# First batch tile's pair-product stage split into a low and a high half, with startup reordered and the low-pair moves issued earlier

A Trainium2 kernel in raw Bass, reviewed for correctness before it was run.

## The reference

~~~python
import numpy as np
import jax
import jax.numpy as jnp
def _softmax(x, axis=-1):
    return jax.nn.softmax(x, axis=axis)
def _gelu(x):
    return jax.nn.gelu(x, approximate=True)
def _silu(x):
    return jax.nn.silu(x)
def _sigmoid(x):
    return jax.nn.sigmoid(x)
def _layernorm(x, axis=-1, eps=1e-05):
    m = jnp.mean(x, axis=axis, keepdims=True)
    v = jnp.var(x, axis=axis, keepdims=True)
    return (x - m) / jnp.sqrt(v + eps)
def _scatter_add(tgt, idx, src, axis=0):
    return tgt.at[idx].add(src)
def _segment_sum(src, seg, n):
    return jax.ops.segment_sum(src, seg, n)
kernel_name = 'mk_rec_standalone_d1_rec_r8_3181fa'
def setup_inputs(seed: int=0):
    np.random.seed(seed)
    _w = jnp.asarray
    def _rec_inputs():
        import jax
        import jax.numpy as jnp
        _rk = jax.random.key(seed)
        r_dense = -0.00338568 + 1.0005 * jax.random.normal(jax.random.fold_in(_rk, 1), (512, 13), jnp.float32)
        r_sparse = jnp.stack([jax.random.randint(jax.random.fold_in(jax.random.fold_in(_rk, 2), 0), (512,), 2, 12500, jnp.int32), jax.random.randint(jax.random.fold_in(jax.random.fold_in(_rk, 2), 1), (512,), 1, 99999, jnp.int32), jax.random.randint(jax.random.fold_in(jax.random.fold_in(_rk, 2), 2), (512,), 0, 12500, jnp.int32), jax.random.randint(jax.random.fold_in(jax.random.fold_in(_rk, 2), 3), (512,), 5, 12500, jnp.int32), jax.random.randint(jax.random.fold_in(jax.random.fold_in(_rk, 2), 4), (512,), 20, 99993, jnp.int32), jax.random.randint(jax.random.fold_in(jax.random.fold_in(_rk, 2), 5), (512,), 0, 99993, jnp.int32), jax.random.randint(jax.random.fold_in(jax.random.fold_in(_rk, 2), 6), (512,), 2, 99999, jnp.int32), jax.random.randint(jax.random.fold_in(jax.random.fold_in(_rk, 2), 7), (512,), 2, 99995, jnp.int32), jax.random.randint(jax.random.fold_in(jax.random.fold_in(_rk, 2), 8), (512,), 0, 99999, jnp.int32), jax.random.randint(jax.random.fold_in(jax.random.fold_in(_rk, 2), 9), (512,), 2, 99986, jnp.int32), jax.random.randint(jax.random.fold_in(jax.random.fold_in(_rk, 2), 10), (512,), 4, 99999, jnp.int32), jax.random.randint(jax.random.fold_in(jax.random.fold_in(_rk, 2), 11), (512,), 15, 99999, jnp.int32), jax.random.randint(jax.random.fold_in(jax.random.fold_in(_rk, 2), 12), (512,), 0, 99989, jnp.int32), jax.random.randint(jax.random.fold_in(jax.random.fold_in(_rk, 2), 13), (512,), 5, 99990, jnp.int32), jax.random.randint(jax.random.fold_in(jax.random.fold_in(_rk, 2), 14), (512,), 2, 99996, jnp.int32), jax.random.randint(jax.random.fold_in(jax.random.fold_in(_rk, 2), 15), (512,), 3, 99994, jnp.int32), jax.random.randint(jax.random.fold_in(jax.random.fold_in(_rk, 2), 16), (512,), 0, 99998, jnp.int32), jax.random.randint(jax.random.fold_in(jax.random.fold_in(_rk, 2), 17), (512,), 13, 99998, jnp.int32), jax.random.randint(jax.random.fold_in(jax.random.fold_in(_rk, 2), 18), (512,), 10, 12498, jnp.int32), jax.random.randint(jax.random.fold_in(jax.random.fold_in(_rk, 2), 19), (512,), 0, 99999, jnp.int32), jax.random.randint(jax.random.fold_in(jax.random.fold_in(_rk, 2), 20), (512,), 0, 99995, jnp.int32), jax.random.randint(jax.random.fold_in(jax.random.fold_in(_rk, 2), 21), (512,), 1, 99998, jnp.int32), jax.random.randint(jax.random.fold_in(jax.random.fold_in(_rk, 2), 22), (512,), 1, 99997, jnp.int32), jax.random.randint(jax.random.fold_in(jax.random.fold_in(_rk, 2), 23), (512,), 2, 99989, jnp.int32), jax.random.randint(jax.random.fold_in(jax.random.fold_in(_rk, 2), 24), (512,), 6, 12500, jnp.int32), jax.random.randint(jax.random.fold_in(jax.random.fold_in(_rk, 2), 25), (512,), 2, 99995, jnp.int32)], axis=1)
        return (r_dense, r_sparse)
    r_dense, r_sparse = _rec_inputs()
    def _L0_rec_setup():
        import jax, jax.numpy as jnp
        import numpy as np
        B = 2048
        NUM_DENSE = 13
        NUM_SPARSE = 26
        VOCAB = 12500
        DIM = 128
        BOTTOM = [512, 256, 128]
        TOP = [1024, 1024, 512, 256, 1]
        NUM_FEAT = 1 + NUM_SPARSE
        _TRIU = np.triu_indices(NUM_FEAT, k=1)
        def _linear_params(key, dims):
            Ws, bs = ([], [])
            for i, (din, dout) in enumerate(zip(dims[:-1], dims[1:])):
                k = jax.random.fold_in(key, i)
                Ws.append(jax.random.normal(k, (din, dout), dtype=jnp.float32) * (1.0 / np.sqrt(din)))
                bs.append(jnp.zeros((dout,), dtype=jnp.float32))
            return (Ws, bs)
        def _mlp(x, Ws, bs):
            for W, b in zip(Ws, bs):
                x = jax.nn.relu(x @ W + b)
            return x
        key = jax.random.key(seed)
        k_dense, k_sparse, k_emb, k_bot, k_top = jax.random.split(key, 5)
        dense = jax.random.normal(k_dense, (B, NUM_DENSE), dtype=jnp.float32)
        sparse = jax.random.randint(k_sparse, (B, NUM_SPARSE), 0, VOCAB, dtype=jnp.int64)
        emb_tables = jax.random.normal(k_emb, (NUM_SPARSE, VOCAB, DIM), dtype=jnp.float32) * 0.01
        bWs, bbs = _linear_params(k_bot, [NUM_DENSE] + BOTTOM)
        inter_dim = NUM_FEAT * (NUM_FEAT - 1) // 2 + BOTTOM[-1]
        tWs, tbs = _linear_params(k_top, [inter_dim] + TOP)
        return {'dense': dense, 'sparse': sparse, 'emb_tables': emb_tables, 'bw0': bWs[0], 'bb0': bbs[0], 'bw1': bWs[1], 'bb1': bbs[1], 'bw2': bWs[2], 'bb2': bbs[2], 'tw0': tWs[0], 'tb0': tbs[0], 'tw1': tWs[1], 'tb1': tbs[1], 'tw2': tWs[2], 'tb2': tbs[2], 'tw3': tWs[3], 'tb3': tbs[3], 'tw4': tWs[4], 'tb4': tbs[4]}
    _L0_rec_all = _L0_rec_setup()
    _L0_rec_in = {k: v for k, v in _L0_rec_all.items() if k in ('emb_tables', 'bw0', 'bb0', 'bw1', 'bb1', 'bw2', 'bb2', 'tw0', 'tb0', 'tw1', 'tb1', 'tw2', 'tb2', 'tw3', 'tb3', 'tw4', 'tb4')}
    del _L0_rec_all
    return {'r_dense': r_dense, 'r_sparse': r_sparse, 'L0_rec_emb_tables': _L0_rec_in['emb_tables'], 'L0_rec_bw0': _L0_rec_in['bw0'], 'L0_rec_bb0': _L0_rec_in['bb0'], 'L0_rec_bw1': _L0_rec_in['bw1'], 'L0_rec_bb1': _L0_rec_in['bb1'], 'L0_rec_bw2': _L0_rec_in['bw2'], 'L0_rec_bb2': _L0_rec_in['bb2'], 'L0_rec_tw0': _L0_rec_in['tw0'], 'L0_rec_tb0': _L0_rec_in['tb0'], 'L0_rec_tw1': _L0_rec_in['tw1'], 'L0_rec_tb1': _L0_rec_in['tb1'], 'L0_rec_tw2': _L0_rec_in['tw2'], 'L0_rec_tb2': _L0_rec_in['tb2'], 'L0_rec_tw3': _L0_rec_in['tw3'], 'L0_rec_tb3': _L0_rec_in['tb3'], 'L0_rec_tw4': _L0_rec_in['tw4'], 'L0_rec_tb4': _L0_rec_in['tb4']}
def reference(r_dense, r_sparse, L0_rec_emb_tables, L0_rec_bw0, L0_rec_bb0, L0_rec_bw1, L0_rec_bb1, L0_rec_bw2, L0_rec_bb2, L0_rec_tw0, L0_rec_tb0, L0_rec_tw1, L0_rec_tb1, L0_rec_tw2, L0_rec_tb2, L0_rec_tw3, L0_rec_tb3, L0_rec_tw4, L0_rec_tb4):
    import jax
    import jax.numpy as jnp
    def _L0_rec_ref(dense, sparse, emb_tables, bw0, bb0, bw1, bb1, bw2, bb2, tw0, tb0, tw1, tb1, tw2, tb2, tw3, tb3, tw4, tb4):
        import jax, jax.numpy as jnp
        import numpy as np
        B = 2048
        NUM_DENSE = 13
        NUM_SPARSE = 26
        VOCAB = 12500
        DIM = 128
        BOTTOM = [512, 256, 128]
        TOP = [1024, 1024, 512, 256, 1]
        NUM_FEAT = 1 + NUM_SPARSE
        _TRIU = np.triu_indices(NUM_FEAT, k=1)
        def _linear_params(key, dims):
            Ws, bs = ([], [])
            for i, (din, dout) in enumerate(zip(dims[:-1], dims[1:])):
                k = jax.random.fold_in(key, i)
                Ws.append(jax.random.normal(k, (din, dout), dtype=jnp.float32) * (1.0 / np.sqrt(din)))
                bs.append(jnp.zeros((dout,), dtype=jnp.float32))
            return (Ws, bs)
        def _mlp(x, Ws, bs):
            for W, b in zip(Ws, bs):
                x = jax.nn.relu(x @ W + b)
            return x
        dense_out = _mlp(dense, [bw0, bw1, bw2], [bb0, bb1, bb2])
        sparse_embeds = emb_tables[jnp.arange(NUM_SPARSE)[None, :], sparse]
        features = jnp.concatenate([dense_out[:, None, :], sparse_embeds], axis=1)
        inter = jnp.einsum('bnd,bmd->bnm', features, features)
        interacted = inter[:, _TRIU[0], _TRIU[1]]
        concat = jnp.concatenate([dense_out, interacted], axis=-1)
        out = _mlp(concat, [tw0, tw1, tw2, tw3, tw4], [tb0, tb1, tb2, tb3, tb4])
        return out.squeeze(-1)
    y = _L0_rec_ref(r_dense, r_sparse, L0_rec_emb_tables, L0_rec_bw0, L0_rec_bb0, L0_rec_bw1, L0_rec_bb1, L0_rec_bw2, L0_rec_bb2, L0_rec_tw0, L0_rec_tb0, L0_rec_tw1, L0_rec_tb1, L0_rec_tw2, L0_rec_tb2, L0_rec_tw3, L0_rec_tb3, L0_rec_tw4, L0_rec_tb4)
    return y
_drawn_inputs = setup_inputs
def setup_inputs(seed=0):
    import zlib
    import numpy as np
    out = dict(_drawn_inputs(seed))
    spreads = {'L0_rec_bb0': (0.0, 0.1),
     'L0_rec_bb1': (0.0, 0.1),
     'L0_rec_bb2': (0.0, 0.1),
     'L0_rec_tb0': (0.0, 0.1),
     'L0_rec_tb1': (0.0, 0.1),
     'L0_rec_tb2': (0.0, 0.1),
     'L0_rec_tb3': (0.0, 0.1)}
    factors = {}
    for name, (base, spread) in spreads.items():
        noise = np.random.default_rng([zlib.crc32(name.encode()), seed]).standard_normal(out[name].shape)
        drawn = base * np.exp(spread * noise) if base else spread * noise
        out[name] = jnp.asarray(drawn.astype(out[name].dtype))
    for name, factor in factors.items():
        out[name] = (out[name] * factor).astype(out[name].dtype)
    return out
~~~

## The kernel before

This version passed the check below.

~~~python
from contextlib import ExitStack
import numpy as np
import concourse.bass as bass
from concourse import mybir
P = 128
TILES = 4
NUM_SPARSE = 26
NUM_DENSE = 13
VOCAB = 12500
DIM = 128
NB = 8
BOTTOM = [512, 256, 128]
TOP = [1024, 1024, 512, 256, 1]
BANK = 512
F32 = mybir.dt.float32
F32R = mybir.dt.float32r
I32 = mybir.dt.int32
ALU = mybir.AluOpType
ACT = mybir.ActivationFunctionType
FEATURES = 1 + NUM_SPARSE
SLOTS = 32
HIGH = 15
SETS_T = 3
LOW_ROWS = [14, 11, 8, 5]
LOW_J = [12, 9, 6, 3]
LAST_SLOT, LAST_ROWS = 16, 2
NLOW = HIGH - 1
GROUPS = P // 4
GCHUNK = 8
CHUNKS = GROUPS // GCHUNK
GROWS = 3 * SLOTS + FEATURES
GCOLS = 4 * NUM_SPARSE
PARTS = [1, 2, 2]
RING = 24
RAW = 5
FJOBS = -(-NUM_SPARSE // 4)
C_BB0, C_BB1, C_BB2, C_TB0, C_TB1, C_TB2, C_TB3, C_TW4, C_TB4 = 0, 4, 6, 7, 15, 23, 27, 29, 31
NCOLS = 32
PIECES = 16
FIRST_PIECE = [0, 4, 12, 16]
def stages():
    order = [("BT",), ("B0", 0), ("W", 0), ("B0", 1), ("W", 1), ("B0", 2), ("W", 2), ("B0", 3), ("W", 3),
             ("F", 0, 0), ("W", 4), ("W", 5), ("B1", 0), ("F", 0, 1), ("W", 6), ("W", 7), ("F", 0, 2), ("W", 8),
             ("W", 9), ("B1", 1), ("F", 0, 3), ("W", 10), ("F", 0, 4), ("B2",), ("W", 11), ("F", 0, 5), ("D", 0),
             ("F", 0, 6), ("W", 12), ("G", 0, 0), ("W", 13), ("G", 0, 1), ("G", 0, 2), ("G", 0, 3), ("F", 1, 0),
             ("F", 1, 1), ("W", 14), ("X", 0), ("W", 15)]
    for k in range(TILES):
        def m(layer, n, part=0):
            return ("M", k, layer, n, part)
        def a(layer, half):
            return ("A", k, layer, half)
        f = [("F", k + 1, j) for j in range(FJOBS)] + [("D", k + 1)]
        g = [("G", k + 1, c) for c in range(CHUNKS)]
        a2, m3, m4 = ("A", k - 1, 2, 0), ("M3", k - 1), ("M4", k - 1)
        if k == 0:
            order += [m(0, 0), f[2], a(0, 0), m(0, 1), a(0, 1), m(1, 0, 0), f[3], m(1, 0, 1), f[4],
                      a(1, 0), m(1, 1, 0), f[5], m(1, 1, 1), f[6], f[7], g[0], a(1, 1), g[1], g[2], g[3],
                      m(2, 0, 0), m(2, 0, 1), ("X", k + 1)]
        elif k + 1 < TILES:
            order += [m(0, 0), f[0], f[1], a(0, 0), m(0, 1), f[2], a2, a(0, 1), m(1, 0, 0), f[3], f[4], m(1, 0, 1),
                      f[5], f[6], f[7], m(1, 1, 0), a(1, 0), g[0], g[1], g[2], g[3], m(1, 1, 1), m3, a(1, 1),
                      m(2, 0, 0), m4, m(2, 0, 1), ("X", k + 1)]
        else:
            order += [m(0, 0), a2, a(0, 0), m(0, 1), m3, a(0, 1), m(1, 0, 0), m4, m(1, 0, 1), m(1, 1, 0), a(1, 0),
                      m(1, 1, 1), a(1, 1), m(2, 0, 0), m(2, 0, 1), a(2, 0), ("M3", k), ("M4", k)]
    return order
ORDER = stages()
T_KINDS = ("F", "A", "M3", "M4")
T_JOB = {s: n for n, s in enumerate(s for s in ORDER if s[0] in T_KINDS)}
O_JOB = {s[:4]: n for n, s in enumerate(s for s in ORDER if s[0] == "M" and s[4] == 0)}
H_JOB = {s: n for n, s in enumerate(s for s in ORDER if s[0] == "A")}
S_JOB = {s: n for n, s in enumerate(s for s in ORDER if s[0] == "A" and s[2] < 2)}
T_STAGE = {n: s for s, n in T_JOB.items()}
def f_put(s):
    n = T_JOB[s]
    return n % 2, sum(T_STAGE[m][0] == "F" for m in range(n % 2, n + 1, 2))
def in_features(j):
    return range(4 * j, min(4 * j + 4, NUM_SPARSE))
def dlrm(nc, tables, sparse, dense, cols, bw0, bw1, bw2, tw0, tw1, tw2, tw3, out):
    with ExitStack() as ctx:
        def sb(name, shape, dt, where=None):
            return (where or ctx).enter_context(nc.sbuf_tensor(name, shape, dt))
        def sem(name):
            return ctx.enter_context(nc.semaphore(name))
        ident = sb("ident", [P, P], F32)
        vec = sb("vec", [P, NCOLS], F32)
        sp_idx = sb("sp_idx", [P, TILES * NUM_SPARSE], I32)
        base = sb("base", [P, TILES * NUM_SPARSE], I32)
        wrap = sb("wrap", [P, TILES * NUM_SPARSE], F32)
        rows = sb("rows", [P, TILES * NUM_SPARSE], I32)
        out_row = sb("out_row", [1, P * TILES], F32)
        h4 = sb("h4", [P, 2, P], F32)
        w3 = sb("w3", [P, 4, TOP[3]], F32)
        emb = sb("emb", [P, RING, DIM], F32)
        FT = sb("FT", [P, P, SLOTS], F32)
        D = sb("D", [P, BANK], F32)
        Dhi = sb("Dhi", [P, BANK], F32R)
        Dlo = sb("Dlo", [P, BANK], F32R)
        X = sb("X", [P, SETS_T, P], F32)
        Xhi = sb("Xhi", [P, SETS_T, P], F32R)
        Xlo = sb("Xlo", [P, SETS_T, P], F32R)
        low = sb("low", [NLOW, NLOW, P], F32)
        z2 = sb("z2", [P, BANK], F32)
        with ExitStack() as early:
            raw = sb("raw", [P, RAW, 1024], F32, early)
        z = sb("z", [P, 1024], F32)
        hhi = [sb(f"hhi{n}", [P, 8, P], F32R) for n in range(2)]
        hlo = [sb(f"hlo{n}", [P, 8, P], F32R) for n in range(2)]
        whi = [sb(f"whi{n}", [P, 4 * (1, 2)[n], 1024], F32R) for n in range(2)]
        wlo = [sb(f"wlo{n}", [P, 4 * (1, 2)[n], 1024], F32R) for n in range(2)]
        with ExitStack() as early:
            dn = sb("dn", [P, TILES, NUM_DENSE], F32, early)
            xT = sb("xT", [NUM_DENSE, BANK], F32, early)
            b0 = sb("b0", [NUM_DENSE, BOTTOM[0]], F32, early)
            b1 = sb("b1", [P, 4, BOTTOM[1]], F32, early)
            b2 = sb("b2", [P, 2, BOTTOM[2]], F32, early)
            g1 = sb("g1", [P, 4, BANK], F32, early)
            g2 = sb("g2", [P, 2, BANK], F32, early)
        whi.append(sb("whi2", [P, 4, 1024], F32R))
        wlo.append(sb("wlo2", [P, 4, 1024], F32R))
        psT = [ctx.enter_context(nc.psum_tensor(f"psT{n}", [P, BANK], F32)) for n in range(2)]
        psG = [ctx.enter_context(nc.psum_tensor(f"psG{n}", [P, 2, BANK], F32)) for n in range(2)]
        psO = [ctx.enter_context(nc.psum_tensor(f"psO{n}", [P, BANK], F32)) for n in range(2)]
        idx_loaded = sem("idx_loaded")
        dense_loaded = sem("dense_loaded")
        vec_loaded = sem("vec_loaded")
        bw_loaded = [sem(f"bw{n}_loaded") for n in range(3)]
        w3_loaded = sem("w3_loaded")
        raw_loaded = [sem(f"raw{n}_loaded") for n in range(RAW)]
        base_made = sem("base_made")
        ident_made = sem("ident_made")
        idx_step = sem("idx_step")
        pads_zero = sem("pads_zero")
        gathered = [sem(f"gathered{n}") for n in range(RING)]
        w_hi_made = sem("w_hi_made")
        w_lo_made = sem("w_lo_made")
        bottom_product = sem("bottom_product")
        bottom_out = sem("bottom_out")
        d_hi_made = sem("d_hi_made")
        d_split = sem("d_split")
        t_full = [sem(f"t_full{n}") for n in range(2)]
        t_put = [sem(f"t_put{n}") for n in range(2)]
        ft0_put = sem("ft0_put")
        g_full = sem("g_full")
        low_taken_dve = sem("low_taken_dve")
        low_taken_act = sem("low_taken_act")
        g_taken_dve = sem("g_taken_dve")
        g_taken_act = sem("g_taken_act")
        low_moved = sem("low_moved")
        x_hi_made = sem("x_hi_made")
        x_split = sem("x_split")
        o_full = [sem(f"o_full{n}") for n in range(2)]
        z_put = sem("z_put")
        h_put = sem("h_put")
        h_hi_made = sem("h_hi_made")
        h_split = sem("h_split")
        h4_put = sem("h4_put")
        row_put = sem("row_put")
        stored = sem("stored")
        w_src = [
            tw0.rearrange("(t p) n -> p t n", p=P),
            tw1.rearrange("(t p) n -> p t n", p=P),
            tw2.rearrange("(u v p) n -> p u v n", p=P, v=2),
        ]
        def piece(p):
            layer = 0 if p < 4 else 1 if p < 12 else 2
            return layer, p - FIRST_PIECE[layer]
        def t_wait_full(eng, s):
            n = T_JOB[s]
            eng.wait_ge(t_full[n % 2], n // 2 + 1)
        def o_wait_full(eng, s):
            n = O_JOB[s[:4]]
            eng.wait_ge(o_full[n % 2], n // 2 + 1)
        block = ctx.enter_context(nc.Block())
        @block.sync
        def _(sp):
            sp.dma_start(sp_idx[:, :], sparse.rearrange("(p k) f -> p (k f)", k=TILES)).then_inc(idx_loaded, 16)
            sp.dma_start(b0[:, :], bw0).then_inc(bw_loaded[0], 16)
            sp.dma_start(b1[:, :, :], bw1.rearrange("(t p) n -> p t n", p=P)).then_inc(bw_loaded[1], 16)
            sp.dma_start(b2[:, :, :], bw2.rearrange("(t p) n -> p t n", p=P)).then_inc(bw_loaded[2], 16)
            for p in range(PIECES):
                if p >= RAW:
                    sp.wait_ge(w_lo_made, p - RAW + 1)
                layer, t = piece(p)
                if p == FIRST_PIECE[2]:
                    sp.wait_ge(gathered[NUM_SPARSE - 3], 16)
                dst = raw[:, p % RAW, :]
                if layer == 2:
                    dst = dst.rearrange("p (v n) -> p v n", v=2)
                sp.dma_start(dst, w_src[layer][:, t]).then_inc(raw_loaded[p % RAW], 16)
            sp.dma_start(w3[:, :, :], tw3.rearrange("(t p) n -> p t n", p=P)).then_inc(w3_loaded, 16)
            for k in range(TILES):
                sp.wait_ge(low_taken_dve, CHUNKS * (k + 1))
                sp.wait_ge(low_taken_act, CHUNKS * (k + 1))
                for q in range(4):
                    r = LOW_ROWS[q]
                    sp.dma_start(X[32 * q + 32 - r:32 * q + 32, :, :],
                                 low[0:r, LOW_J[q] - 1:LOW_J[q] - 1 + SETS_T, :]).then_inc(low_moved, 16)
                sp.wait_ge(g_taken_dve, CHUNKS * (k + 1))
                sp.wait_ge(g_taken_act, CHUNKS * (k + 1))
                sp.dma_start(X[LAST_SLOT:LAST_SLOT + LAST_ROWS, 0:2, :],
                             low[0:LAST_ROWS, 0:2, :]).then_inc(low_moved, 16)
            sp.wait_ge(row_put, TILES)
            sp.dma_start(out.rearrange("(a n) -> a n", a=1), out_row[:, :]).then_inc(stored, 16)
            sp.wait_ge(stored, 16)
        @block.gpsimd
        def _(pool):
            nc.gpsimd.iota(base[:, :], pattern=[[0, TILES], [VOCAB, NUM_SPARSE]], base=0,
                           channel_multiplier=0).then_inc(base_made, 1)
            nc.gpsimd.memset(ident[:, :], 0.0).then_inc(ident_made, 1)
            pool.wait_ge(ident_made, 1)
            nc.gpsimd.affine_select(out=ident[:, :], in_=ident[:, :], compare_op=ALU.not_equal, fill=1.0, base=0,
                                    pattern=[[-1, P]], channel_multiplier=1).then_inc(ident_made, 1)
            pool.wait_ge(idx_step, 4)
            for n in range(TILES * NUM_SPARSE):
                if n >= RING:
                    k, f = divmod(n - RING, NUM_SPARSE)
                    t_wait_full(pool, ("F", k, f // 4))
                nc.gpsimd.indirect_dma_start(
                    out=emb[:, n % RING, :], out_offset=None, in_=tables,
                    in_offset=bass.IndirectOffsetOnAxis(ap=rows[:, n:n + 1], axis=0),
                ).then_inc(gathered[n % RING], 16)
        @block.tensor
        def _(pe):
            def t_bank(s):
                n = T_JOB[s]
                if n >= 2:
                    before = T_STAGE[n - 2]
                    if before[0] == "F":
                        bank, count = f_put(before)
                        pe.wait_ge(t_put[bank], count)
                    elif before[0] == "A":
                        pe.wait_ge(h_put, 2 * (H_JOB[before] + 1))
                    elif before[0] == "M3":
                        pe.wait_ge(h4_put, before[1] + 1)
                    else:
                        pe.wait_ge(row_put, before[1] + 1)
                return psT[n % 2], t_full[n % 2]
            def features(s):
                ps, full = t_bank(s)
                for a, f in enumerate(in_features(s[2])):
                    n = s[1] * NUM_SPARSE + f
                    pe.wait_ge(gathered[n % RING], 16 * (n // RING + 1))
                    last = nc.tensor.transpose(ps[:, P * a:P * a + P], emb[:, n % RING, :], ident[:, :])
                last.then_inc(full, 1)
            def gram(k, c):
                m = k * CHUNKS + c
                if c == 0:
                    for bank, count in sorted(dict(f_put(("F", k, j)) for j in range(FJOBS)).items()):
                        pe.wait_ge(t_put[bank], count)
                    pe.wait_ge(ft0_put, k + 1)
                if m >= 2:
                    pe.wait_ge(g_taken_dve, m - 1)
                    pe.wait_ge(g_taken_act, m - 1)
                for g in range(GCHUNK):
                    b = 4 * (GCHUNK * c + g)
                    last = nc.tensor.matmul(
                        psG[m % 2][0:GROWS, g // 4, GCOLS * (g % 4):GCOLS * (g % 4) + GCOLS],
                        FT[:, b:b + 4, :].rearrange("p b f -> p (b f)")[:, 0:GROWS], FT[:, b:b + 4, 1:1 + NUM_SPARSE], start=True, stop=True)
                last.then_inc(g_full, 1)
            def product(s):
                _, k, layer, n, part = s
                j = O_JOB[s[:4]]
                if j >= 2 and part == 0:
                    pe.wait_ge(z_put, j - 1)
                kt = PARTS[layer] * 4
                for t in range(4 * part, 4 * part + 4):
                    if layer == 0:
                        hi, lo = ((Dhi[:, P * k:P * k + P], Dlo[:, P * k:P * k + P]) if t == 0 else
                                  (Xhi[:, t - 1, :], Xlo[:, t - 1, :]))
                        pe.wait_ge(*((d_split, 1) if t == 0 else (x_split, k + 1)))
                    else:
                        hi, lo = hhi[layer - 1][:, t, :], hlo[layer - 1][:, t, :]
                        if t % 4 == 0:
                            pe.wait_ge(h_split, S_JOB[("A", k, layer - 1, t // 4)] + 1)
                    if layer < 2:
                        w = [x[layer][:, t, BANK * n:BANK * n + BANK] for x in (whi, wlo)]
                        pe.wait_ge(w_lo_made, FIRST_PIECE[layer] + t + 1)
                    else:
                        w = [x[2][:, t // 2, BANK * (t % 2):BANK * (t % 2) + BANK] for x in (whi, wlo)]
                        pe.wait_ge(w_lo_made, FIRST_PIECE[2] + t // 2 + 1)
                    for i, (a, b) in enumerate(((hi, w[0]), (hi, w[1]), (lo, w[0]))):
                        last = nc.tensor.matmul(psO[j % 2][:, :], a, b, start=(t == 0 and i == 0),
                                                stop=(t == kt - 1 and i == 2))
                if t == kt - 1:
                    last.then_inc(o_full[j % 2], 1)
            def turn(s):
                _, k, layer, half = s
                pe.wait_ge(z_put, O_JOB["M", k, layer, half] + 1)
                ps, full = t_bank(s)
                src = z2 if layer == 2 else z
                for a in range(4):
                    at = BANK * half + P * a
                    last = nc.tensor.transpose(ps[:, P * a:P * a + P], src[:, at:at + P], ident[:, :])
                last.then_inc(full, 1)
            for s in ORDER:
                if s[0] == "BT":
                    pe.wait_ge(ident_made, 2)
                    pe.wait_ge(dense_loaded, 16)
                    for k in range(TILES):
                        last = nc.tensor.transpose(psO[0][0:NUM_DENSE, P * k:P * k + P], dn[:, k, :], ident[:, :])
                    last.then_inc(bottom_product, 1)
                elif s[0] == "B0":
                    pe.wait_ge(bottom_out, 1)
                    pe.wait_ge(bw_loaded[0], 16)
                    nc.tensor.matmul(psG[s[1] // 2][:, s[1] % 2, :], b0[:, P * s[1]:P * s[1] + P], xT[:, :],
                                     start=True, stop=True).then_inc(bottom_product, 1)
                elif s[0] == "B1":
                    pe.wait_ge(bw_loaded[1], 16)
                    for t in range(4):
                        pe.wait_ge(bottom_out, 2 + t)
                        last = nc.tensor.matmul(psO[s[1]][:, :], b1[:, t, P * s[1]:P * s[1] + P], g1[:, t, :],
                                                start=(t == 0), stop=(t == 3))
                    last.then_inc(bottom_product, 1)
                elif s[0] == "B2":
                    pe.wait_ge(bw_loaded[2], 16)
                    for t in range(2):
                        pe.wait_ge(bottom_out, 6 + t)
                        last = nc.tensor.matmul(psG[0][:, 0, :], b2[:, t, :], g2[:, t, :],
                                                start=(t == 0), stop=(t == 1))
                    last.then_inc(bottom_product, 1)
                elif s[0] == "F":
                    features(s)
                elif s[0] == "G":
                    gram(s[1], s[2])
                elif s[0] == "M":
                    product(s)
                elif s[0] == "A":
                    turn(s)
                elif s[0] == "M3":
                    ps, full = t_bank(s)
                    pe.wait_ge(w3_loaded, 16)
                    pe.wait_ge(h_put, 2 * (H_JOB["A", s[1], 2, 0] + 1))
                    for m in range(2):
                        for t in range(4):
                            last = nc.tensor.matmul(ps[:, P * m:P * m + P], w3[:, t, P * m:P * m + P],
                                                    z2[:, P * t:P * t + P], start=(t == 0), stop=(t == 3))
                    last.then_inc(full, 1)
                elif s[0] == "M4":
                    ps, full = t_bank(s)
                    pe.wait_ge(h4_put, s[1] + 1)
                    for t in range(2):
                        last = nc.tensor.matmul(ps[0:1, 0:P], vec[:, C_TW4 + t:C_TW4 + t + 1], h4[:, t, :],
                                                start=(t == 0), stop=(t == 1))
                    last.then_inc(full, 1)
        def put_features(copy, eng, s):
            t_wait_full(eng, s)
            n = T_JOB[s]
            fs = in_features(s[2])
            return copy(FT[:, :, 1 + fs[0]:1 + fs[0] + len(fs)],
                        psT[n % 2][:, 0:P * len(fs)].rearrange("p (f b) -> p b f", f=len(fs))).then_inc(t_put[n % 2], 1)
        def take_pairs(copy, eng, k, c, batches, taken):
            m = k * CHUNKS + c
            eng.wait_ge(g_full, m + 1)
            def pairs(b):
                return psG[m % 2][:, :, 0:4 * GCOLS].rearrange("p u (g c j) -> p j u g c", g=4, c=4)[:, :, :, :, b]
            def at(dst, b):
                return dst[:, :, 4 * GCHUNK * c + b:4 * GCHUNK * (c + 1):4].rearrange("p j (u g) -> p j u g", u=2)
            for b in batches:
                last = copy(at(low, b), pairs(b)[32 * b:32 * b + NLOW, 0:NLOW])
            last.then_inc(taken[0], 1)
            for b in batches:
                for q in range(4):
                    r, j = SLOTS - LOW_ROWS[q], HIGH - 1 + SETS_T * q
                    last = copy(at(X[32 * q:32 * q + r], b), pairs(b)[32 * b:32 * b + r, j:j + SETS_T])
            last.then_inc(taken[1], 1)
        @block.vector
        def _(dve):
            nc.vector.memset(FT[:, :, 1 + NUM_SPARSE:SLOTS], 0.0).then_inc(pads_zero, 1)
            dve.wait_ge(idx_loaded, 16)
            nc.vector.tensor_scalar(wrap[:, :], sp_idx[:, :], 0.0, float(VOCAB), ALU.is_lt,
                                    ALU.mult).then_inc(idx_step, 1)
            dve.wait_ge(idx_step, 1)
            nc.vector.tensor_tensor(wrap[:, :], wrap[:, :], sp_idx[:, :], ALU.add).then_inc(idx_step, 1)
            dve.wait_ge(idx_step, 2)
            nc.vector.tensor_scalar(wrap[:, :], wrap[:, :], 0.0, float(VOCAB - 1), ALU.max,
                                    ALU.min).then_inc(idx_step, 1)
            dve.wait_ge(idx_step, 3)
            dve.wait_ge(base_made, 1)
            nc.vector.tensor_tensor(rows[:, :], wrap[:, :], base[:, :], ALU.add).then_inc(idx_step, 1)
            dve.wait_ge(vec_loaded, 16)
            for s in ORDER:
                if s[0] == "W":
                    layer, t = piece(s[1])
                    dve.wait_ge(w_hi_made, s[1] + 1)
                    if layer == 2:
                        dve.wait_ge(bottom_product, 8)
                    nc.vector.tensor_tensor(wlo[layer][:, t, :], raw[:, s[1] % RAW, :],
                                            whi[layer][:, t, :].bitcast(F32), ALU.subtract).then_inc(w_lo_made, 1)
                elif s[0] == "B2":
                    dve.wait_ge(bottom_out, 8)
                    nc.vector.tensor_copy(Dhi[:, :], D[:, :]).then_inc(d_hi_made, 1)
                    dve.wait_ge(d_hi_made, 1)
                    nc.vector.tensor_tensor(Dlo[:, :], D[:, :], Dhi[:, :].bitcast(F32), ALU.subtract).then_inc(d_split, 1)
                elif s[0] == "F":
                    if s[2] % 2 == 0:
                        put_features(nc.vector.tensor_copy, dve, s)
                elif s[0] == "D":
                    nc.vector.tensor_copy(FT[:, :, 0], D[:, P * s[1]:P * s[1] + P]).then_inc(ft0_put, 1)
                elif s[0] == "G":
                    take_pairs(nc.vector.tensor_copy, dve, s[1], s[2], (0, 1), (low_taken_dve, g_taken_dve))
                elif s[0] == "X":
                    dve.wait_ge(low_moved, 16 * 5 * (s[1] + 1))
                    dve.wait_ge(g_taken_act, CHUNKS * (s[1] + 1))
                    nc.vector.tensor_copy(Xhi[:, :, :], X[:, :, :]).then_inc(x_hi_made, 1)
                    dve.wait_ge(x_hi_made, s[1] + 1)
                    nc.vector.tensor_tensor(Xlo[:, :, :], X[:, :, :], Xhi[:, :, :].bitcast(F32),
                                            ALU.subtract).then_inc(x_split, 1)
                elif s[0] == "A" and s[2] < 2:
                    h = z[:, BANK * s[3]:BANK * s[3] + BANK].rearrange("p (a b) -> p a b", b=P)
                    hi, lo = (x[s[2]][:, 4 * s[3]:4 * s[3] + 4, :] for x in (hhi, hlo))
                    for a in range(0, 4, 2):
                        dve.wait_ge(h_put, 2 * H_JOB[s] + 1 + a // 2)
                        nc.vector.tensor_copy(hi[:, a:a + 2], h[:, a:a + 2]).then_inc(h_hi_made, 1)
                    dve.wait_ge(h_hi_made, 2 * (S_JOB[s] + 1))
                    nc.vector.tensor_tensor(lo, h, hi.bitcast(F32), ALU.subtract).then_inc(h_split, 1)
        @block.scalar
        def _(act):
            act.dma_start(dn[:, :, :], dense.rearrange("(p k) f -> p k f", k=TILES)).then_inc(dense_loaded, 16)
            act.dma_start(vec[:, :], cols).then_inc(vec_loaded, 16)
            made = [0]
            def relu(dst, src, col):
                return nc.scalar.activation(dst, src, ACT.Relu, bias=vec[0:dst.shape[0], col:col + 1])
            def bottom(dst, src, col):
                made[0] += 1
                act.wait_ge(bottom_product, made[0])
                last = (nc.scalar.copy(dst, src) if col is None else relu(dst, src, col))
                last.then_inc(bottom_out, 1)
            for s in ORDER:
                if s[0] == "W":
                    layer, t = piece(s[1])
                    act.wait_ge(raw_loaded[s[1] % RAW], 16 * (s[1] // RAW + 1))
                    if layer == 2:
                        act.wait_ge(bottom_product, 8)
                    nc.scalar.copy(whi[layer][:, t, :], raw[:, s[1] % RAW, :]).then_inc(w_hi_made, 1)
                elif s[0] == "BT":
                    bottom(xT[:, :], psO[0][0:NUM_DENSE, :], None)
                    act.wait_ge(vec_loaded, 16)
                elif s[0] == "B0":
                    bottom(g1[:, s[1], :], psG[s[1] // 2][:, s[1] % 2, :], C_BB0 + s[1])
                elif s[0] == "B1":
                    bottom(g2[:, s[1], :], psO[s[1]][:, :], C_BB1 + s[1])
                elif s[0] == "B2":
                    bottom(D[:, :], psG[0][:, 0, :], C_BB2)
                elif s[0] == "F" and s[2] % 2 == 1:
                    put_features(nc.scalar.copy, act, s)
                elif s[0] == "G":
                    if s[2] == 0 and s[1] > 0:
                        act.wait_ge(x_split, s[1])
                    take_pairs(nc.scalar.copy, act, s[1], s[2], (2, 3), (low_taken_act, g_taken_act))
                elif s[0] == "M" and s[4] == PARTS[s[2]] - 1:
                    _, k, layer, half, _ = s
                    o_wait_full(act, s)
                    if layer == 2:
                        dst = z2[:, :]
                    else:
                        dst = z[:, BANK * half:BANK * half + BANK]
                        if (k, layer) == (0, 0):
                            act.wait_ge(w_lo_made, PIECES)
                        else:
                            before = (k, 0) if layer == 1 else (k - 1, 1)
                            act.wait_ge(h_split, S_JOB[("A", *before, half)] + 1)
                    nc.scalar.copy(dst, psO[O_JOB[s[:4]] % 2][:, :]).then_inc(z_put, 1)
                elif s[0] == "A":
                    _, k, layer, half = s
                    n = T_JOB[s]
                    t_wait_full(act, s)
                    dst = z2 if layer == 2 else z
                    col = (C_TB0, C_TB1, C_TB2)[layer] + 4 * half
                    for a in range(4):
                        at = BANK * half + P * a
                        last = relu(dst[:, at:at + P], psT[n % 2][:, P * a:P * a + P], col + a)
                        if a % 2:
                            last.then_inc(h_put, 1)
                elif s[0] == "M3":
                    n = T_JOB[s]
                    t_wait_full(act, s)
                    for m in range(2):
                        last = relu(h4[:, m, :], psT[n % 2][:, P * m:P * m + P], C_TB3 + m)
                    last.then_inc(h4_put, 1)
                elif s[0] == "M4":
                    n = T_JOB[s]
                    t_wait_full(act, s)
                    relu(out_row[0:1, s[1]:P * TILES:TILES], psT[n % 2][0:1, 0:P], C_TB4).then_inc(row_put, 1)
_LAYOUT = ["tables", "sparse", "dense", "cols", "bw0", "bw1", "bw2", "tw0", "tw1", "tw2", "tw3"]
def row_order():
    first, total = BOTTOM[-1], BOTTOM[-1] + 351
    pair = {}
    for i in range(27):
        for j in range(i + 1, 27):
            pair[i, j] = first + len(pair)
    order = np.full(4 * P, total)
    order[:first] = np.arange(first)
    def place(t, slot, i, j):
        order[P * (1 + t) + slot] = pair.pop((i, j))
    for q in range(4):
        for t in range(SETS_T):
            for i in range(HIGH + SETS_T * q + t):
                place(t, 32 * q + i, i, HIGH + SETS_T * q + t)
            for i in range(LOW_J[q] + t):
                place(t, 32 * q + 32 - LOW_ROWS[q] + i, i, LOW_J[q] + t)
    for t in range(2):
        for i in range(1 + t):
            place(t, LAST_SLOT + i, i, 1 + t)
    assert not pair
    return order
def kernel(**inputs):
    import concourse.bacc as _bacc
    from concourse.bass_utils import run_bass_kernel_spmd as _run
    a = {n.replace("L0_rec_", ""): np.ascontiguousarray(x) for n, x in inputs.items()}
    def by_partition(x):
        return x.reshape(-1, P).T
    cols = np.zeros((P, NCOLS), np.float32)
    for name, at in (("bb0", C_BB0), ("bb1", C_BB1), ("bb2", C_BB2), ("tb0", C_TB0), ("tb1", C_TB1), ("tb2", C_TB2),
                     ("tb3", C_TB3), ("tw4", C_TW4)):
        x = by_partition(a[name])
        cols[:, at:at + x.shape[1]] = x
    cols[0, C_TB4] = a["tb4"][0]
    tw0 = np.concatenate([a["tw0"], np.zeros((1, TOP[0]), np.float32)])[row_order()]
    given = {
        "tables": a["emb_tables"].reshape(NUM_SPARSE * VOCAB, DIM), "sparse": a["r_sparse"], "dense": a["r_dense"],
        "cols": cols, "bw0": a["bw0"], "bw1": a["bw1"], "bw2": a["bw2"], "tw0": tw0, "tw1": a["tw1"],
        "tw2": a["tw2"], "tw3": a["tw3"],
    }
    nc = _bacc.Bacc("TRN2", target_bir_lowering=False, num_devices=1)
    args = [nc.dram_tensor(f"in_{n}", given[n].shape, mybir.dt.from_np(given[n].dtype), kind="ExternalInput").ap()
            for n in _LAYOUT]
    out = nc.dram_tensor("out", (P * TILES,), F32, kind="ExternalOutput").ap()
    dlrm(nc, *args, out)
    r = _run(nc, [{f"in_{n}": given[n] for n in _LAYOUT}], core_ids=[0])
    return r.results[0]["out"]
~~~

## The change

The change lets the first tile's Gram work start once sixteen sparse features have been gathered, instead of all twenty-six. A low pass (`GL`) computes columns 0 to 13 with the ungathered slots held at zero, and a high pass (`GH`) computes columns 14 to 25 after the rest arrive. The low pairs are moved into `X` before the last weight pieces are loaded. `take_pairs` now avoids rows 16 and 17 of the first two sets, so all five moves can be issued together without waiting for the high pairs.

~~~diff
--- before.py
+++ after.py
@@ -38,13 +38,14 @@
 NCOLS = 32
 PIECES = 16
 FIRST_PIECE = [0, 4, 12, 16]
 def stages():
-    order = [("BT",), ("B0", 0), ("W", 0), ("B0", 1), ("W", 1), ("B0", 2), ("W", 2), ("B0", 3), ("W", 3),
-             ("F", 0, 0), ("W", 4), ("W", 5), ("B1", 0), ("F", 0, 1), ("W", 6), ("W", 7), ("F", 0, 2), ("W", 8),
-             ("W", 9), ("B1", 1), ("F", 0, 3), ("W", 10), ("F", 0, 4), ("B2",), ("W", 11), ("F", 0, 5), ("D", 0),
-             ("F", 0, 6), ("W", 12), ("G", 0, 0), ("W", 13), ("G", 0, 1), ("G", 0, 2), ("G", 0, 3), ("F", 1, 0),
-             ("F", 1, 1), ("W", 14), ("X", 0), ("W", 15)]
+    order = [("BT",), ("B0", 0), ("W", 0), ("B0", 1), ("W", 1), ("B0", 2), ("W", 2), ("B0", 3),
+             ("F", 0, 0), ("B1", 0), ("W", 3), ("W", 4), ("F", 0, 1), ("B1", 1), ("W", 5), ("W", 6), ("B2",), ("F", 0, 2),
+             ("D", 0), ("F", 0, 3), ("W", 7),
+             ("GL", 0, 0), ("W", 8), ("GL", 0, 1), ("GL", 0, 2), ("W", 9), ("GL", 0, 3), ("F", 0, 4), ("F", 0, 5), ("W", 10),
+             ("F", 0, 6), ("GH", 0, 0), ("W", 11), ("GH", 0, 1), ("GH", 0, 2), ("GH", 0, 3), ("F", 1, 0),
+             ("F", 1, 1), ("X", 0), ("W", 12), ("W", 13), ("W", 14), ("W", 15)]
     for k in range(TILES):
         def m(layer, n, part=0):
             return ("M", k, layer, n, part)
         def a(layer, half):
@@ -70,8 +71,10 @@
 O_JOB = {s[:4]: n for n, s in enumerate(s for s in ORDER if s[0] == "M" and s[4] == 0)}
 H_JOB = {s: n for n, s in enumerate(s for s in ORDER if s[0] == "A")}
 S_JOB = {s: n for n, s in enumerate(s for s in ORDER if s[0] == "A" and s[2] < 2)}
 T_STAGE = {n: s for s, n in T_JOB.items()}
+G_JOB = {s: n for n, s in enumerate(s for s in ORDER if s[0] in ("G", "GL", "GH"))}
+G_STAGE = {n: s for s, n in G_JOB.items()}
 def f_put(s):
     n = T_JOB[s]
     return n % 2, sum(T_STAGE[m][0] == "F" for m in range(n % 2, n + 1, 2))
 def in_features(j):
@@ -173,8 +176,17 @@
             eng.wait_ge(o_full[n % 2], n // 2 + 1)
         block = ctx.enter_context(nc.Block())
         @block.sync
         def _(sp):
+            def move_low(k):
+                sp.wait_ge(low_taken_dve, CHUNKS * (k + 1))
+                sp.wait_ge(low_taken_act, CHUNKS * (k + 1))
+                for q in range(4):
+                    r = LOW_ROWS[q]
+                    sp.dma_start(X[32 * q + 32 - r:32 * q + 32, :, :],
+                                 low[0:r, LOW_J[q] - 1:LOW_J[q] - 1 + SETS_T, :]).then_inc(low_moved, 16)
+                sp.dma_start(X[LAST_SLOT:LAST_SLOT + LAST_ROWS, 0:2, :],
+                             low[0:LAST_ROWS, 0:2, :]).then_inc(low_moved, 16)
             sp.dma_start(sp_idx[:, :], sparse.rearrange("(p k) f -> p (k f)", k=TILES)).then_inc(idx_loaded, 16)
             sp.dma_start(b0[:, :], bw0).then_inc(bw_loaded[0], 16)
             sp.dma_start(b1[:, :, :], bw1.rearrange("(t p) n -> p t n", p=P)).then_inc(bw_loaded[1], 16)
             sp.dma_start(b2[:, :, :], bw2.rearrange("(t p) n -> p t n", p=P)).then_inc(bw_loaded[2], 16)
@@ -182,25 +194,17 @@
                 if p >= RAW:
                     sp.wait_ge(w_lo_made, p - RAW + 1)
                 layer, t = piece(p)
                 if p == FIRST_PIECE[2]:
+                    move_low(0)
                     sp.wait_ge(gathered[NUM_SPARSE - 3], 16)
                 dst = raw[:, p % RAW, :]
                 if layer == 2:
                     dst = dst.rearrange("p (v n) -> p v n", v=2)
                 sp.dma_start(dst, w_src[layer][:, t]).then_inc(raw_loaded[p % RAW], 16)
             sp.dma_start(w3[:, :, :], tw3.rearrange("(t p) n -> p t n", p=P)).then_inc(w3_loaded, 16)
-            for k in range(TILES):
-                sp.wait_ge(low_taken_dve, CHUNKS * (k + 1))
-                sp.wait_ge(low_taken_act, CHUNKS * (k + 1))
-                for q in range(4):
-                    r = LOW_ROWS[q]
-                    sp.dma_start(X[32 * q + 32 - r:32 * q + 32, :, :],
-                                 low[0:r, LOW_J[q] - 1:LOW_J[q] - 1 + SETS_T, :]).then_inc(low_moved, 16)
-                sp.wait_ge(g_taken_dve, CHUNKS * (k + 1))
-                sp.wait_ge(g_taken_act, CHUNKS * (k + 1))
-                sp.dma_start(X[LAST_SLOT:LAST_SLOT + LAST_ROWS, 0:2, :],
-                             low[0:LAST_ROWS, 0:2, :]).then_inc(low_moved, 16)
+            for k in range(1, TILES):
+                move_low(k)
             sp.wait_ge(row_put, TILES)
             sp.dma_start(out.rearrange("(a n) -> a n", a=1), out_row[:, :]).then_inc(stored, 16)
             sp.wait_ge(stored, 16)
         @block.gpsimd
@@ -242,22 +246,30 @@
                     n = s[1] * NUM_SPARSE + f
                     pe.wait_ge(gathered[n % RING], 16 * (n // RING + 1))
                     last = nc.tensor.transpose(ps[:, P * a:P * a + P], emb[:, n % RING, :], ident[:, :])
                 last.then_inc(full, 1)
-            def gram(k, c):
-                m = k * CHUNKS + c
+            def gram(s):
+                kind, k, c = s
+                m = G_JOB[s]
                 if c == 0:
-                    for bank, count in sorted(dict(f_put(("F", k, j)) for j in range(FJOBS)).items()):
+                    last_job = (HIGH - 1) // 4 if kind == "GL" else FJOBS - 1
+                    for bank, count in sorted(dict(f_put(("F", k, j)) for j in range(last_job + 1)).items()):
                         pe.wait_ge(t_put[bank], count)
                     pe.wait_ge(ft0_put, k + 1)
+                    pe.wait_ge(pads_zero, 1)
                 if m >= 2:
-                    pe.wait_ge(g_taken_dve, m - 1)
-                    pe.wait_ge(g_taken_act, m - 1)
+                    kind2, k2, c2 = G_STAGE[m - 2]
+                    dve_taken, act_taken = ((low_taken_dve, low_taken_act) if kind2 == "GL" else
+                                            (g_taken_dve, g_taken_act))
+                    pe.wait_ge(dve_taken, CHUNKS * k2 + c2 + 1)
+                    pe.wait_ge(act_taken, CHUNKS * k2 + c2 + 1)
+                j0, j1 = {"G": (0, NUM_SPARSE), "GL": (0, NLOW), "GH": (NLOW, NUM_SPARSE)}[kind]
                 for g in range(GCHUNK):
                     b = 4 * (GCHUNK * c + g)
-                    last = nc.tensor.matmul(
-                        psG[m % 2][0:GROWS, g // 4, GCOLS * (g % 4):GCOLS * (g % 4) + GCOLS],
-                        FT[:, b:b + 4, :].rearrange("p b f -> p (b f)")[:, 0:GROWS], FT[:, b:b + 4, 1:1 + NUM_SPARSE], start=True, stop=True)
+                    to = psG[m % 2][0:GROWS, g // 4, GCOLS * (g % 4):GCOLS * (g % 4) + GCOLS]
+                    last = nc.tensor.matmul(to.rearrange("p (b j) -> p b j", b=4)[:, :, j0:j1],
+                                            FT[:, b:b + 4, :].rearrange("p b f -> p (b f)")[:, 0:GROWS],
+                                            FT[:, b:b + 4, 1 + j0:1 + j1], start=True, stop=True)
                 last.then_inc(g_full, 1)
             def product(s):
                 _, k, layer, n, part = s
                 j = O_JOB[s[:4]]
@@ -320,10 +332,10 @@
                                                 start=(t == 0), stop=(t == 1))
                     last.then_inc(bottom_product, 1)
                 elif s[0] == "F":
                     features(s)
-                elif s[0] == "G":
-                    gram(s[1], s[2])
+                elif s in G_JOB:
+                    gram(s)
                 elif s[0] == "M":
                     product(s)
                 elif s[0] == "A":
                     turn(s)
@@ -348,26 +360,31 @@
             n = T_JOB[s]
             fs = in_features(s[2])
             return copy(FT[:, :, 1 + fs[0]:1 + fs[0] + len(fs)],
                         psT[n % 2][:, 0:P * len(fs)].rearrange("p (f b) -> p b f", f=len(fs))).then_inc(t_put[n % 2], 1)
-        def take_pairs(copy, eng, k, c, batches, taken):
-            m = k * CHUNKS + c
+        def take_pairs(copy, eng, s, batches, low_taken, g_taken):
+            kind, k, c = s
+            m = G_JOB[s]
             eng.wait_ge(g_full, m + 1)
             def pairs(b):
                 return psG[m % 2][:, :, 0:4 * GCOLS].rearrange("p u (g c j) -> p j u g c", g=4, c=4)[:, :, :, :, b]
             def at(dst, b):
                 return dst[:, :, 4 * GCHUNK * c + b:4 * GCHUNK * (c + 1):4].rearrange("p j (u g) -> p j u g", u=2)
-            for b in batches:
-                last = copy(at(low, b), pairs(b)[32 * b:32 * b + NLOW, 0:NLOW])
-            last.then_inc(taken[0], 1)
-            for b in batches:
-                for q in range(4):
-                    r, j = SLOTS - LOW_ROWS[q], HIGH - 1 + SETS_T * q
-                    last = copy(at(X[32 * q:32 * q + r], b), pairs(b)[32 * b:32 * b + r, j:j + SETS_T])
-            last.then_inc(taken[1], 1)
+            if kind != "GH":
+                for b in batches:
+                    last = copy(at(low, b), pairs(b)[32 * b:32 * b + NLOW, 0:NLOW])
+                last.then_inc(low_taken, 1)
+            if kind != "GL":
+                for b in batches:
+                    for q in range(4):
+                        for t0, t1, r in (((0, 2, LAST_SLOT), (2, 3, LAST_SLOT + LAST_ROWS)) if q == 0 else
+                                          ((0, SETS_T, SLOTS - LOW_ROWS[q]),)):
+                            j = HIGH - 1 + SETS_T * q
+                            last = copy(at(X[32 * q:32 * q + r, t0:t1], b),
+                                        pairs(b)[32 * b:32 * b + r, j + t0:j + t1])
+                last.then_inc(g_taken, 1)
         @block.vector
         def _(dve):
-            nc.vector.memset(FT[:, :, 1 + NUM_SPARSE:SLOTS], 0.0).then_inc(pads_zero, 1)
             dve.wait_ge(idx_loaded, 16)
             nc.vector.tensor_scalar(wrap[:, :], sp_idx[:, :], 0.0, float(VOCAB), ALU.is_lt,
                                     ALU.mult).then_inc(idx_step, 1)
             dve.wait_ge(idx_step, 1)
@@ -377,8 +394,9 @@
                                     ALU.min).then_inc(idx_step, 1)
             dve.wait_ge(idx_step, 3)
             dve.wait_ge(base_made, 1)
             nc.vector.tensor_tensor(rows[:, :], wrap[:, :], base[:, :], ALU.add).then_inc(idx_step, 1)
+            nc.vector.memset(FT[:, :, 4 * ((HIGH - 1) // 4 + 1) + 1:SLOTS], 0.0).then_inc(pads_zero, 1)
             dve.wait_ge(vec_loaded, 16)
             for s in ORDER:
                 if s[0] == "W":
                     layer, t = piece(s[1])
@@ -392,14 +410,16 @@
                     nc.vector.tensor_copy(Dhi[:, :], D[:, :]).then_inc(d_hi_made, 1)
                     dve.wait_ge(d_hi_made, 1)
                     nc.vector.tensor_tensor(Dlo[:, :], D[:, :], Dhi[:, :].bitcast(F32), ALU.subtract).then_inc(d_split, 1)
                 elif s[0] == "F":
+                    if s[1:] == (0, 4):
+                        dve.wait_ge(g_full, CHUNKS)
                     if s[2] % 2 == 0:
                         put_features(nc.vector.tensor_copy, dve, s)
                 elif s[0] == "D":
                     nc.vector.tensor_copy(FT[:, :, 0], D[:, P * s[1]:P * s[1] + P]).then_inc(ft0_put, 1)
-                elif s[0] == "G":
-                    take_pairs(nc.vector.tensor_copy, dve, s[1], s[2], (0, 1), (low_taken_dve, g_taken_dve))
+                elif s in G_JOB:
+                    take_pairs(nc.vector.tensor_copy, dve, s, (0, 1), low_taken_dve, g_taken_dve)
                 elif s[0] == "X":
                     dve.wait_ge(low_moved, 16 * 5 * (s[1] + 1))
                     dve.wait_ge(g_taken_act, CHUNKS * (s[1] + 1))
                     nc.vector.tensor_copy(Xhi[:, :, :], X[:, :, :]).then_inc(x_hi_made, 1)
@@ -442,13 +462,15 @@
                     bottom(g2[:, s[1], :], psO[s[1]][:, :], C_BB1 + s[1])
                 elif s[0] == "B2":
                     bottom(D[:, :], psG[0][:, 0, :], C_BB2)
                 elif s[0] == "F" and s[2] % 2 == 1:
+                    if s[1:] == (0, 5):
+                        act.wait_ge(g_full, CHUNKS)
                     put_features(nc.scalar.copy, act, s)
-                elif s[0] == "G":
+                elif s in G_JOB:
                     if s[2] == 0 and s[1] > 0:
                         act.wait_ge(x_split, s[1])
-                    take_pairs(nc.scalar.copy, act, s[1], s[2], (2, 3), (low_taken_act, g_taken_act))
+                    take_pairs(nc.scalar.copy, act, s, (2, 3), low_taken_act, g_taken_act)
                 elif s[0] == "M" and s[4] == PARTS[s[2]] - 1:
                     _, k, layer, half, _ = s
                     o_wait_full(act, s)
                     if layer == 2:
~~~

## The check

The check is the build for the chip, then a run in the instruction-level simulator with its race detector on. The run must end, and the outputs must be finite and agree with the reference within bounds. The ways it can end:

A. it passes
B. a data race: two accesses to the same memory (SBUF, PSUM or DRAM) that nothing orders, a PSUM bank conflict among them
C. a semaphore race: a wait that different increments can meet, or an increment or clear that is not ordered with a wait and can change what the wait sees
D. deadlock or hang: instructions wait on each other for ever, whether the build finds the cycle, the simulator stops, or the run times out
E. NaN or inf turns up in an output or on the way
F. wrong values: finite, but they differ from the reference by more than the check allows
G. a read of memory that was never written or still holds another tile's data, or an access out of bounds
H. the build refuses the kernel: no space, an operand or instruction that the hardware rules do not allow, or a check of the builder such as low-precision accumulation
I. the chip stops the program with an error

## The review, before the run

**Feature slots.** The memset now zeroes slots 17 to 31 (`4 * ((HIGH - 1) // 4 + 1) + 1` is 17). `F(0,0..3)` fill slots 1 to 16 and `D(0)` fills slot 0. `GL` waits for `t_put` 2 and 2, `ft0_put` 1 and `pads_zero` 1, so its 123 stationary columns are all written. `F(0,4)` and `F(0,5)` wait for `g_full` 4 before overwriting zeros that PE was reading. `F(0,6)` follows on DVE. Safe.

**psG reuse.** Jobs are `GL` 0–3, `GH` 4–7, then `G` from 8.
- Job 4 waits for low taken 3, and job 5 for low taken 4.
- Job 6 waits for g taken 1, job 8 for 3, and job 10 for 5.
- Every count matches one increment per chunk per engine.
- The bottom MLP's use of `psG` ends before `ft0_put`, which job 0 waits for.
- DVE reads quadrants 0 and 1, and ACT reads quadrants 2 and 3, as before.

**PSUM contents.** Each product is a single `start=True` matmul, so clearing the bits loses no data. `GL` reads columns 0–13 and `GH` reads columns 14–25, each freshly written.

**Deadlock.** `move_low(0)` sits before piece 12. The low pass needs only pieces up to 9 in the engine orders, and all of those are issued earlier. `X(0)` needs those moves and `g_taken_act` 4. Pieces 12 to 15 need `w_lo_made` 8 to 11, which W11 already satisfies. The T-job order is unchanged, and the bottom counters still run 1 to 8 in the same order on PE and ACT.

**Layout.** Set 0 uses 15 rows and set 1 uses 16. Set 2 uses 17 and copies 18. The DMA to `X[16:18, 0:2]` no longer overlaps any copy. The other DMA rows (18–31, 53–63, 88–95, 123–127) are disjoint from the copies. Unused slots hold finite values against zero weight rows.

**`low` and old `X`.** `X(k-1)` waits for `low_moved` before the next tile's pairs are taken. ACT also waits for `x_split`. `move_low(k)` waits for both engines' low copies, which come after that. Safe.

**`X` read by DVE.** This is the place to trust least. Stage `X` reads the whole of `X` into `Xhi`. It waits for `low_moved` at `16 * 5 * (s[1] + 1)` and for `g_taken_act`. Part of `X` is written by DVE itself in `take_pairs`, signalled by `g_taken_dve`.

Previously SP waited for `g_taken_dve` before the fifth move, so full `low_moved` also covered DVE's own copies. `move_low` waits only for `low_taken_dve` and `low_taken_act`, so that path is gone.

- Tile 0: PE's `GH(0,3)` waits for `g_taken_dve` 2, and DVE's later wait for `F(1,0)` inherits that. Chunks 0 and 1 are therefore ordered. Nothing DVE waits for before `X(0)` covers chunks 2 and 3.
- Tile 1: `low_taken_dve` 8 is raised before the last chunk's ten DVE copies into `X`. `X(1)` is the next DVE stage after `G(1,3)`.

Both accesses are on DVE, but issue order does not complete a write. The Trainium skill's VectorE page ("VectorE: DVE Perf Modes") says a same-engine read-after-write is not made safe by the drain and can return stale data without a semaphore. The code follows that rule elsewhere: `idx_step`, `d_hi_made`, `x_hi_made` and `h_hi_made` exist to order DVE writes before DVE reads. No such wait covers `X`. The DMA delay probably makes the values right in practice, but a race detector looks for an ordering edge.

The remaining doubt is whether the detector takes program order on one engine as sufficient. No DVE read-after-write in the earlier version shows that it does.

Chances: A 17%, B 74%, C 2%, D 2%, E 1%, F 2%, G 1%, H 1%, I 0%.

Forecast: B

## The result

The version failed with a data race.

~~~text
RaceCondition: Single-core race (core 0)
READ(X) without proper synchronization with prior op WRITE(X) which is DVE instruction #53, but this READ is only synchronized with DVE instructions through #52.
Prior Instruction I-1862 : DVE TensorCopy wait:S[g_full]>=7 out=[dt.float32@X_set+64:[[384, 16], [128, 2], [4, 8]]] in=[dt.float32@psG0_set+14:[[1024, 16], [1, 2], [512, 2], [104, 4]]] 
Current Instruction I-1887 : DVE TensorCopy wait:S[g_taken_act]>=4 out=[dt.float32r@Xhi_set:[[384, 128], [1, 384]]] in=[dt.float32@X_set:[[384, 128], [1, 384]]]  update:S[x_hi_made]++1
~~~

## The repair

A later version passed the same check. Against the failing version:

~~~diff
--- before.py
+++ after.py
@@ -396,7 +396,6 @@
             dve.wait_ge(base_made, 1)
             nc.vector.tensor_tensor(rows[:, :], wrap[:, :], base[:, :], ALU.add).then_inc(idx_step, 1)
             nc.vector.memset(FT[:, :, 4 * ((HIGH - 1) // 4 + 1) + 1:SLOTS], 0.0).then_inc(pads_zero, 1)
-            dve.wait_ge(vec_loaded, 16)
             for s in ORDER:
                 if s[0] == "W":
                     layer, t = piece(s[1])
@@ -421,6 +420,7 @@
                     take_pairs(nc.vector.tensor_copy, dve, s, (0, 1), low_taken_dve, g_taken_dve)
                 elif s[0] == "X":
                     dve.wait_ge(low_moved, 16 * 5 * (s[1] + 1))
+                    dve.wait_ge(g_taken_dve, CHUNKS * (s[1] + 1))
                     dve.wait_ge(g_taken_act, CHUNKS * (s[1] + 1))
                     nc.vector.tensor_copy(Xhi[:, :, :], X[:, :, :]).then_inc(x_hi_made, 1)
                     dve.wait_ge(x_hi_made, s[1] + 1)
~~~

## Which parts matter

Each of these was run through the same check:

- only the part of the repair at lines 399 to 399 (from `dve.wait_ge(vec_loaded, 16)`) of the failing version: failed with a data race, as before
- only the part of the repair at lines 424 to 424 (from `dve.wait_ge(g_taken_act, CHUNKS * (s[1] + 1))`) of the failing version: passed the check

## Why

**The fault.** DVE writes part of `X` in `take_pairs` and later reads all of `X` in stage `X`:

`nc.vector.tensor_copy(Xhi[:, :, :], X[:, :, :]).then_inc(x_hi_made, 1)`

In front of that copy, stage `X` itself has only two waits, `dve.wait_ge(low_moved, 16 * 5 * (s[1] + 1))` and `dve.wait_ge(g_taken_act, CHUNKS * (s[1] + 1))`. Neither names DVE's own copies, which are counted by `g_taken_dve`.

**What ordered them before.** SP used to wait for `g_taken_dve` and `g_taken_act` at `CHUNKS * (k + 1)` before the fifth move into `X`. Reaching 80 on `low_moved` for tile 0 needs that fifth move, so the wait carried all of DVE's copies with it. The new `move_low` waits only for `low_taken_dve` and `low_taken_act`. The fifth move no longer overlaps the pair copies, so dropping the SP wait is sound for the move itself. It also removed the only full edge from DVE's writes to DVE's read in tiles 0 and 1.

**The tool's message, counted out.** The prior write waits for `g_full` 7, which is Gram job 6, `GH(0,2)`. Its offset 64 is 4 · 8 · 2 + 0, so chunk 2, batch 0. Its 16 partitions and two sets are the first copy for `q == 0`. The reader writes `Xhi` and carries the wait `g_taken_act` >= 4, so it is `X(0)`.

Counting DVE instructions from 1:
- The four index steps and the memset end at 5.
- The list up to `W` 7 ends at 18.
- The low pass with `W` 8 and `W` 9 ends at 28.
- `F(0,4)`, `W` 10 and `F(0,6)` end at 31.
- `GH(0,0)` has ten copies and ends at 41, and `W` 11 is 42.
- `GH(0,1)` ends at 52, so `GH(0,2)` begins at 53.

The reader is covered through 52 because PE's `GH(0,3)`, job 7, reuses the bank of job 5 and waits for `g_taken_dve` 2, raised by `GH(0,1)`. DVE inherits that through PE's later signals: ACT's fourth `g_taken_act` follows `g_full` 8, and `F(1,0)` follows `GH(0,3)` on PE. Nothing carries copies 53 onward.

**The repair.** `dve.wait_ge(g_taken_dve, CHUNKS * (s[1] + 1))` restores the edge. The fourth increment rides on the last copy of `GH(0,3)`, and the same arithmetic holds for later tiles. Alone, this line passed. It is a real ordering, tied to completion of the writes, and not a way round the checker.

The removal of `dve.wait_ge(vec_loaded, 16)` has nothing to do with the race. Alone, it failed as before. No DVE line reads `vec`.

**Not settled.** The run stopped at tile 0. The same missing edge for `X(1)`, over the pair copies of `G(1,3)`, follows from the code but was not reported. Before `X(2)` and `X(3)`, DVE's stage `("A", k, 1, 1)` waits for `h_hi_made` on DVE copies issued after that tile's pair copies, which by the tool's way of counting covers them. Whether the failing version would have computed right values is not run.

## On a chip

The Trainium skill ("VectorE: DVE Perf Modes") measured stale reads between two consecutive DVE operations with no semaphore, so a missing edge of this kind can do harm. Here it may not: by that page's model of held instructions, the first DVE instruction after the pair copies, whose last output starts in quadrant 3, writes SBUF from quadrant 0 and so starts only after every earlier Vector instruction has finished. That is a model applied to the code and was not run, so harm from this version on a chip is not shown.

## The review in hindsight

The review was right, in both letter and place. The deciding step was to ask what the removed SP wait had carried besides its own move: "Previously SP waited for `g_taken_dve` before the fifth move, so full `low_moved` also covered DVE's own copies." It then followed the paths that remained and concluded "Nothing DVE waits for before `X(0)` covers chunks 2 and 3", which is where the tool drew the line: copies through 52 covered, and 53, the first of chunk 2, not.

The doubt it kept was whether program order on DVE counts as an edge for the checker. The run answers that it does not.

One small gap: it cited the stale-read measurement and relied on the DMA delay for likely right values, without applying the same page's hold rule, which bears on the chip more directly. That did not affect the forecast.

## What to carry to other kernels

When a wait is removed because the operation behind it no longer needs it, list every later reader that relied on it through a semaphore further down the chain. Here a DMA's completion count had been ordering one engine's writes before that same engine's read. In hand-synchronised code, check for each read that some wait or explicit drain covers the completion of every earlier write to those bytes, the reading engine's own writes included: the checker did not accept program order on DVE as ordering a write before a read.
